# A change to a kernel

A Trainium2 kernel in Tile for eight cores. Each change is traced through the code before it is run; then its result is given, and at the end why.

## The inputs

From the reference program:

~~~python
kernel_name = 'mk_seq_postln_d1_jaxref_r8_14185c'
_drawn_inputs = setup_float32
def setup_float32(seed: int=0):
    np.random.seed(seed)
    _w = jnp.asarray
    def _L0_attn_setup():
        import jax, jax.numpy as jnp
        import numpy as np
        HIDDEN = 256
        NUM_HEADS = 16
        HEAD_SIZE = HIDDEN // NUM_HEADS
        SEQ = 256
        BATCH = 2
        def alibi_causal_bias(seq_len: int, num_heads: int) -> jnp.ndarray:
            i = jnp.arange(seq_len)[:, None]
            j = jnp.arange(seq_len)[None, :]
            dist = -(i - j).astype(jnp.float32)
            causal = jnp.where(j > i, -jnp.inf, 0.0)
            base = jnp.where(j > i, 0.0, dist) + causal
            if num_heads <= 8:
                slopes = jnp.asarray([1.0 / 2 ** k for k in range(num_heads)], jnp.float32)
            else:
                slopes = jnp.asarray([1.0 / 2 ** (k / 2) for k in range(num_heads)], jnp.float32)
            return slopes[None, :, None, None] * dist[None, None] * (j <= i)[None, None] + causal[None, None]
        key = jax.random.key(0)
        ks = jax.random.split(key, 3)
        sd = 1.0 / np.sqrt(HIDDEN)
        return {'x': jax.random.normal(ks[0], (BATCH, SEQ, HIDDEN), jnp.float32), 'Wqkv': jax.random.normal(ks[1], (HIDDEN, 3 * HIDDEN), jnp.float32) * sd, 'bqkv': jnp.zeros((3 * HIDDEN,), jnp.float32), 'Wo': jax.random.normal(ks[2], (HIDDEN, HIDDEN), jnp.float32) * sd, 'bo': jnp.zeros((HIDDEN,), jnp.float32)}
    _L0_attn_in = _L0_attn_setup()
    def _L0_ffn_setup():
        import jax, jax.numpy as jnp
        import numpy as np
        D_MODEL = 256
        D_EXPERT = 1024
        EPS = 1e-08
        def ternary_quant(w):
            scale = jnp.mean(jnp.abs(w)) + EPS
            q = jnp.clip(jnp.round(w / scale), -1.0, 1.0) * scale
            return w + jax.lax.stop_gradient(q - w)
        key = jax.random.key(0)
        k_x, k_up, k_gate, k_down = jax.random.split(key, 4)
        std_in = 1.0 / np.sqrt(D_MODEL)
        std_exp = 1.0 / np.sqrt(D_EXPERT)
        return {'x': jax.random.normal(k_x, (4, 256, D_MODEL), dtype=jnp.float32), 'W_up': jax.random.normal(k_up, (D_EXPERT, D_MODEL), dtype=jnp.float32) * std_in, 'W_gate': jax.random.normal(k_gate, (D_EXPERT, D_MODEL), dtype=jnp.float32) * std_in, 'W_down': jax.random.normal(k_down, (D_MODEL, D_EXPERT), dtype=jnp.float32) * std_exp}
    _L0_ffn_in = _L0_ffn_setup()
    _d = {'L0_attn_x': _L0_attn_in['x'], 'L0_attn_Wqkv': _L0_attn_in['Wqkv'], 'L0_attn_bqkv': _L0_attn_in['bqkv'], 'L0_attn_Wo': _L0_attn_in['Wo'], 'L0_attn_bo': _L0_attn_in['bo'], 'L0_ffn_W_up': _L0_ffn_in['W_up'], 'L0_ffn_W_gate': _L0_ffn_in['W_gate'], 'L0_ffn_W_down': _L0_ffn_in['W_down']}
    _x0 = _d['L0_attn_x']
    _d['L0_attn_x'] = jax.random.normal(jax.random.fold_in(jax.random.key(0), 1), (8, 512, 256), dtype=_x0.dtype)
    del _x0
    return _d
def setup_float32(seed=0):
    import zlib
    import numpy as np
    out = dict(_drawn_inputs(seed))
    spreads = {'L0_attn_bqkv': (0.0, 0.1), 'L0_attn_bo': (0.0, 0.1)}
    factors = {}
    for name, (base, spread) in spreads.items():
        noise = np.random.default_rng([zlib.crc32(name.encode()), seed]).standard_normal(out[name].shape)
        drawn = base * np.exp(spread * noise) if base else spread * noise
        out[name] = jnp.asarray(drawn.astype(out[name].dtype))
    for name, factor in factors.items():
        out[name] = (out[name] * factor).astype(out[name].dtype)
    return out
def setup_inputs():
    return {k: jnp.asarray(v).astype(jnp.bfloat16) for k, v in setup_float32(0).items()}
~~~

## The kernel

This version passes the check below.

~~~python
import ml_dtypes
import numpy as np
import concourse.bass as bass
from concourse import mybir
BF = mybir.dt.bfloat16
F32 = mybir.dt.float32
I32 = mybir.dt.int32
ACT = mybir.ActivationFunctionType
ALU = mybir.AluOpType
AX = mybir.AxisListType
ALL8 = ("core_a", "core_b", "hbm")
GROUP = [list(range(8))]
NH, HD, NT, D = 16, 16, 4, 256
def input_shard_spec():
    return {
        "L0_attn_x": (ALL8, None, None),
        "L0_ffn_W_up": (ALL8, None),
        "L0_ffn_W_gate": (ALL8, None),
        "L0_ffn_W_down": (None, ALL8),
    }
def _bf16_parts(v, n):
    parts, rest = [], np.float64(np.float32(v))
    for _ in range(n):
        p = np.float64(np.float32(rest).astype(ml_dtypes.bfloat16))
        parts.append(p)
        rest = rest - p
    return parts
def _aug_tables():
    pos = np.arange(512)
    mov = np.zeros((4, 512), np.float32)
    mov[0] = 1.0
    mov[1] = 1.0
    mov[2] = (pos // 256) * 256
    mov[3] = pos % 256
    sta = np.zeros((4, 2, 4, 4, 32), np.float32)
    for h in range(NH):
        c = _bf16_parts(4.0 * np.float32(1.0 / 2 ** (h / 2)), 3)
        t, r = h // 4, h % 4
        for k in range(3):
            for m in range(2):
                a = 16 + 2 * k + m
                sta[1, 0, t, r, a] = c[k]
                sta[2 + m, 1, t, r, a] = 1.0
                b = 22 + 2 * k + m
                sta[2 + m, 0, t, r, b] = -1.0
                sta[1, 1, t, r, b] = c[k]
            sta[1, 1, t, r, 28 + k] = 1.0
    return mov.astype(ml_dtypes.bfloat16), sta.reshape(4, 1024)[1:4].astype(ml_dtypes.bfloat16)
def kernel(tc, ins, outs):
    nc = tc.nc
    x, wqkv, bqkv = ins["L0_attn_x"], ins["L0_attn_Wqkv"], ins["L0_attn_bqkv"]
    wo, bo = ins["L0_attn_Wo"], ins["L0_attn_bo"]
    wup, wgate, wdown = ins["L0_ffn_W_up"], ins["L0_ffn_W_gate"], ins["L0_ffn_W_down"]
    out = outs[0]
    mov_np, sta_np = _aug_tables()
    mov_d = nc.inline_tensor(mov_np, name="augmov")
    sta_d = nc.inline_tensor(sta_np, name="augsta")
    ids = np.arange(128)
    tab_np = np.zeros((128, 256), np.float32)
    tab_np[:, 0:128] = np.eye(128)
    tab_np[:, 128:256] = np.where(ids[None, :] < ids[:, None], -1e30, 0.0)
    tab_d = nc.inline_tensor(tab_np.astype(ml_dtypes.bfloat16), name="tab")
    rm_np = np.zeros((128, 8), np.float32)
    for r in range(4):
        rm_np[r * 32:(r + 1) * 32, r] = 1.0
        rm_np[r * 32:r * 32 + 16, 4 + r] = 1.0
    rm_d = nc.inline_tensor(rm_np, name="rowmask")
    from contextlib import ExitStack
    with ExitStack() as ctx:
        const = ctx.enter_context(tc.tile_pool(name="const", bufs=1))
        work = ctx.enter_context(tc.tile_pool(name="work", bufs=2))
        ps = ctx.enter_context(tc.tile_pool(name="ps", bufs=1, space=bass.MemoryType.PSUM))
        x_sb = const.tile([128, NT, D], BF, name="x_sb")
        tab = const.tile([128, 256], BF, name="tab")
        idn, tri = tab[:, 0:128], tab[:, 128:256]
        w_sb = const.tile([128, 2, 768], BF, name="w_sb")
        wu_n = const.tile([128, 256], BF, name="wu_n")
        wg_n = const.tile([128, 256], BF, name="wg_n")
        wd_n = const.tile([128, 2, 128], BF, name="wd_n")
        mov = const.tile([128, 512], BF, name="mov")
        sta = const.tile([128, 1024], BF, name="sta")
        bvo = const.tile([128, 512], BF, name="bvo")
        rm = const.tile([128, 8], F32, name="rm")
        wo_sb = const.tile([128, 2, 256], BF, name="wo_sb")
        warm = const.tile([128, 512], BF, name="warm")
        wp = const.tile([128, 2, 32, 32], BF, name="wp")
        ones_col = const.tile([128, 1], F32, name="ones_col")
        ones_row = const.tile([1, 128], F32, name="ones_row")
        mhalf = const.tile([128, 1], F32, name="mhalf")
        v_sb = const.tile([128, NT, NH, 17], BF, name="v_sb")
        xT = const.tile([128, 2, 512], BF, name="xT")
        E = mybir.EngineType
        pre = ctx.enter_context(ExitStack())
        pre.enter_context(tc.manual_schedule(engines={E.PE, E.DVE, E.Activation, E.Pool, E.SP}))
        nc.sync.dma_start(out=x_sb[:, 0:2], in_=x[0, 0:256].rearrange("(t p) d -> p t d", p=128))
        nc.scalar.dma_start(out=tab[:], in_=tab_d[:, :])
        nc.sync.dma_start(out=x_sb[:, 2:4], in_=x[0, 256:512].rearrange("(t p) d -> p t d", p=128))
        nc.scalar.dma_start(out=w_sb[:], in_=wqkv[:, :].rearrange("(k p) c -> p k c", p=128))
        nc.vector.memset(warm[:], 0.0)
        nc.vector.memset(sta[:], 0.0)
        nc.vector.memset(mov[:], 0.0)
        nc.vector.memset(wp[:, :, :, 16:32], 0.0)
        nc.vector.memset(ones_col[:], 1.0)
        nc.vector.memset(ones_row[:], 1.0)
        nc.vector.memset(mhalf[:], -0.5)
        nc.gpsimd.memset(bvo[:], 0.0)
        nc.gpsimd.memset(v_sb[:, :, :, 16:17], 1.0)
        nc.sync.dma_start(out=mov[0:4, :], in_=mov_d[:, :])
        nc.scalar.dma_start(out=sta[1:4, :], in_=sta_d[:, :])
        nc.sync.dma_start(
            out=sta[0:1, :].rearrange("o (a b) -> o a b", b=32)[:, :, 0:16],
            in_=bqkv[0:512].rearrange("(o a b) -> o a b", o=1, b=16),
        )
        nc.sync.dma_start(out=wu_n[:], in_=wup[:, :])
        nc.scalar.dma_start(out=wg_n[:], in_=wgate[:, :])
        nc.sync.dma_start(out=wd_n[:], in_=wdown[:, :].rearrange("(k p) e -> p k e", p=128))
        nc.gpsimd.dma_start(out=bvo[0:1, 0:256], in_=bqkv[512:768].rearrange("(o d) -> o d", o=1))
        nc.gpsimd.dma_start(out=bvo[0:1, 256:512], in_=bo[:].rearrange("(o d) -> o d", o=1))
        nc.sync.dma_start(out=rm[:], in_=rm_d[:, :])
        nc.sync.dma_start(out=wo_sb[:], in_=wo[:, :].rearrange("(k p) c -> p k c", p=128))
        wps = ps.tile([128, 512], F32, name="wps", tag="o")
        for _ in range(7):
            nc.tensor.matmul(wps[:], lhsT=warm[:, 0:128], rhs=warm[:], start=True, stop=True)
        for half in range(2):
            tp = ps.tile([128, 2, 256], BF, name="tp", tag="m" if half else "y")
            for kt in range(2):
                for t in range(2):
                    nc.tensor.transpose(tp[:, kt, t * 128:(t + 1) * 128], x_sb[:, 2 * half + t, kt * 128:(kt + 1) * 128], idn)
            if half:
                for kt in range(2):
                    nc.vector.tensor_copy(wp[:, kt, :, 0:16], w_sb[:, kt, 0:512].rearrange("p (a b) -> p a b", b=16))
                nc.vector.tensor_copy(xT[:, :, 256:512], tp[:])
            else:
                nc.scalar.copy(xT[:, :, 0:256], tp[:])
        part = const.tile([128, 3], F32, name="part")
        junk = const.tile([128, 256], BF, name="junk")
        every = const.tile([1, 8, 3], F32, name="every")
        psum_s = const.tile([1, 3], F32, name="psum_s")
        tot = const.tile([128, 3], F32, name="tot")
        scl = const.tile([128, 3], F32, name="scl")
        thr = const.tile([128, 6], F32, name="thr")
        cy = const.tile([128, 2], F32, name="cy")
        mine = const.tile([128, 768], BF, name="mine")
        tern = const.tile([128, 2, 3, 256], BF, name="tern")
        wall = const.tile([128, 8, 768], BF, name="wall")
        qk = const.tile([128, 4, 2, 512], BF, name="qk")
        qbd = const.tile([128, 4, NT, 4, 128], BF, name="qbd")
        am = const.tile([128, 4, 2], F32, name="am")
        kT = lambda t, a, b: qk[:, t, 1, a:b]
        wn = (wu_n[:], wg_n[:], wd_n[:].rearrange("p k e -> p (k e)"))
        def gather(cc, n, dst, src):
            return cc.remote_dma_broadcast_einops(dst, src, remote_sem=cc.sems[n], repeat="R p f -> S p R f")
        def weight_sums():
            for m in range(3):
                nc.scalar.activation(junk[:], wn[m], ACT.Abs, accum_out=part[:, m:m + 1])
        def weight_totals():
            p3 = ps.tile([1, 3], F32, name="p3", tag="m")
            nc.tensor.matmul(p3[:], lhsT=ones_col[:], rhs=part[:], start=True, stop=True)
            nc.vector.tensor_copy(psum_s[:], p3[:])
            with tc.collective(replica_groups=GROUP, shared_outs=[every[:]], sems=1) as cc:
                inc = gather(cc, 0, every[:], psum_s[:])
                cc.wait_inc(cc.sems[0], inc, acquire=[every[:]])
        def weight_scales():
            p24 = ps.tile([128, 24], F32, name="p24", tag="m")
            nc.tensor.matmul(p24[:], lhsT=ones_row[:], rhs=every[:].rearrange("p r f -> p (r f)"), start=True, stop=True)
            nc.vector.tensor_reduce(tot[:], p24[:].rearrange("p (r f) -> p f r", f=3), AX.X, ALU.add)
        def weight_quant():
            n = 1.0 / (1024 * 256)
            nc.vector.tensor_scalar(thr[:, 3:6], tot[:], -0.5 * n, -0.5e-8, ALU.mult, ALU.add)
            nc.vector.tensor_scalar(thr[:, 0:3], tot[:], 0.5 * n, 0.5e-8, ALU.mult, ALU.add)
            nc.vector.tensor_scalar(scl[:], tot[:], n, 1e-8, ALU.mult, ALU.add)
            for m in range(3):
                nc.vector.tensor_scalar(tern[:, 0, m, :], wn[m], thr[:, m:m + 1], None, ALU.is_gt)
                nc.vector.tensor_scalar(tern[:, 1, m, :], wn[m], thr[:, 3 + m:4 + m], -1.0, ALU.is_lt, ALU.mult)
        def weight_turn():
            for m in range(3):
                pw = ps.tile([128, 256], F32, name="wt", tag=("y", "m", "g")[m])
                for k in range(2):
                    for sgn in range(2):
                        nc.tensor.matmul(pw[:, k * 128:(k + 1) * 128], lhsT=tern[:, sgn, m, k * 128:(k + 1) * 128], rhs=idn, start=sgn == 0, stop=sgn == 1)
                nc.scalar.copy(mine[:, m * 256:(m + 1) * 256], pw[:])
        tags = ["S", "u", "S", "g", "S", "o", "S", "u"]
        pqs = {}
        def project_aug(t):
            for which in range(2):
                o = which * 512 + t * 128
                pqs[t, which] = ps.tile([128, 512], F32, name="pq", tag=tags[2 * t + which], bufs=3 if which == 0 else 1)
                nc.tensor.matmul(pqs[t, which][:], lhsT=sta[:, o:o + 128], rhs=mov[:], start=True, stop=False)
        def project(t):
            for which in range(2):
                pq = pqs[t, which]
                for kt in range(2):
                    a = which * 16 + t * 4
                    nc.tensor.matmul(pq[:], lhsT=wp[:, kt, a:a + 4, :].rearrange("p a b -> p (a b)"), rhs=xT[:, kt, :], start=False, stop=kt == 1)
                nc.scalar.copy(qk[:, t, which, :], pq[:])
        def peak(t):
            nc.vector.tensor_reduce(am[:, t, :], qk[:, t], AX.X, ALU.max, apply_absolute_value=True)
        def spread(t, eng, heads=range(4)):
            for r in heads:
                eng.tensor_scalar(qbd[:, t, :, r, :], qk[:, t, 0, :].rearrange("p (a i) -> p a i", a=NT), rm[:, r:r + 1], None, ALU.mult)
        def values(t):
            pv = ps.tile([128, 256], F32, name="pv", tag="SuSg"[t] if t % 2 else "S", bufs=1 if t % 2 else 3)
            nc.tensor.matmul(pv[:], lhsT=mov[:, 0:128], rhs=bvo[:, 0:256], start=True, stop=False)
            for kt in range(2):
                nc.tensor.matmul(pv[:], lhsT=xT[:, kt, t * 128:(t + 1) * 128], rhs=w_sb[:, kt, 512:768], start=False, stop=kt == 1)
            nc.scalar.copy(v_sb[:, t, :, 0:16], pv[:].rearrange("p (h d) -> p h d", d=16))
        weight_sums()
        project_aug(0)
        project(0)
        spread(0, nc.vector)
        project_aug(1)
        weight_totals()
        project(1)
        peak(0)
        project_aug(2)
        weight_scales()
        project(2)
        weight_quant()
        peak(1)
        spread(1, nc.gpsimd, (0, 1))
        project_aug(3)
        project(3)
        peak(2)
        weight_turn()
        with tc.collective(replica_groups=GROUP, shared_outs=[wall[:]], sems=1) as cc:
            inc = gather(cc, 0, wall[:], mine[:])
            spread(1, nc.gpsimd, (2, 3))
            for t in range(NT):
                values(t)
            peak(3)
            amp = const.tile([128, 4, 1], F32, name="amp")
            nc.vector.tensor_tensor(amp[:], am[:, :, 0:1], am[:, :, 1:2], ALU.mult)
            prod = const.tile([128, 4, 4], F32, name="prod")
            nc.vector.tensor_tensor(prod[:], amp[:].to_broadcast([128, 4, 4]),
                                    rm[:, 4:8].rearrange("p (o r) -> p o r", o=1).to_broadcast([128, 4, 4]), ALU.mult)
            pb = ps.tile([1, 16], F32, name="pb", tag="o")
            nc.tensor.matmul(pb[:], lhsT=ones_col[:], rhs=prod[:].rearrange("p t r -> p (t r)"), start=True, stop=True)
            bnd = const.tile([1, 1], F32, name="bnd")
            nc.vector.tensor_reduce(bnd[:], pb[:], AX.X, ALU.max)
            flag = const.tile([1, 1], I32, name="flag")
            nc.vector.tensor_scalar(flag[:], bnd[:], 4.0 * 72.0, None, ALU.is_gt)
            cc.wait_inc(cc.sems[0], inc, acquire=[wall[:]])
        pre.close()
        unsafe = nc.values_load(flag[0:1, 0:1], min_val=0, max_val=1)
        with tc.If(unsafe > 0, preferred_fallthrough_block=False):
            mrow = const.tile([128, 4, 32], BF, name="mrow")
            nc.vector.memset(mrow[:], 0.0)
            for t in range(4):
                for it in range(NT):
                    n = (it + 1) * 128
                    mx = work.tile([128, 4], F32, name="mx")
                    for r in range(4):
                        sf = ps.tile([128, 512], F32, name="sf", tag="S", bufs=3)
                        qr = work.tile([128, 128], BF, name="qr")
                        nc.vector.tensor_scalar(qr[:], qk[:, t, 0, it * 128:n], rm[:, r:r + 1], None, ALU.mult)
                        nc.tensor.matmul(sf[:, 0:n], lhsT=qr[:], rhs=kT(t, 0, n), start=True, stop=False)
                        nc.tensor.matmul(sf[:, it * 128:n], lhsT=tri, rhs=idn, start=False, stop=True)
                        nc.vector.tensor_reduce(mx[:, r:r + 1], sf[:, 0:n], AX.X, ALU.max)
                    nc.vector.tensor_scalar(mx[:], mx[:], -1.0, None, ALU.mult)
                    for c in range(3):
                        nc.vector.tensor_copy(mrow[:, :, 28 + c], mx[:])
                        if c < 2:
                            nc.vector.tensor_tensor(mx[:], mx[:], mrow[:, :, 28 + c], ALU.subtract)
                    mt = ps.tile([128, 128], F32, name="mt", tag="m")
                    nc.tensor.matmul(mt[:], lhsT=mrow[:].rearrange("p a b -> p (a b)"), rhs=idn, start=True, stop=True)
                    nc.vector.tensor_tensor(qk[:, t, 0, it * 128:n], mt[:], qk[:, t, 0, it * 128:n], ALU.add)
            spread(0, nc.vector)
            spread(1, nc.vector)
        spread(2, nc.vector)
        spread(3, nc.vector)
        nc.vector.tensor_tensor(cy[:, 0:1], thr[:, 0:1], scl[:, 1:2], ALU.mult)
        nc.vector.tensor_tensor(cy[:, 1:2], cy[:, 0:1], scl[:, 2:3], ALU.mult)
        x1 = const.tile([128, NT, D], BF, name="x1")
        ob = const.tile([128, NT, D], BF, name="ob")
        def layernorm(s_ap, out_ap):
            st = work.tile([128, 6], F32, name="st")
            mv = work.tile([128, 2], F32, name="mv")
            nc.vector.bn_stats(st[:], s_ap)
            nc.vector.bn_aggr(mv[:], st[:])
            ve = work.tile([128, 1], F32, name="ve")
            nc.vector.tensor_scalar(ve[:], mv[:, 1:2], 1e-5, None, ALU.add)
            rs = work.tile([128, 1], F32, name="rs")
            nc.gpsimd.tensor_tensor(rs[:], ve[:], mhalf[:], ALU.pow)
            nc.vector.tensor_scalar(out_ap, s_ap, mv[:, 0:1], rs[:], ALU.subtract, ALU.mult)
        def transposed(src, name):
            pt = ps.tile([128, 2, 128], BF, name="tp2", tag="m")
            for k in range(2):
                nc.tensor.transpose(pt[:, k, :], src[:, k * 128:(k + 1) * 128], idn)
            t = work.tile([128, 2, 128], BF, name=name)
            nc.vector.tensor_copy(t[:], pt[:])
            return t
        def post(it, o_sb):
            y = ps.tile([128, D], F32, name="y1", tag="y")
            nc.tensor.matmul(y[:], lhsT=idn, rhs=x_sb[:, it, :], start=True, stop=False)
            nc.tensor.matmul(y[:], lhsT=mov[:, 0:128], rhs=bvo[:, 256:512], start=False, stop=False)
            oT = transposed(o_sb[:].rearrange("p h d -> p (h d)"), "oT")
            yield
            for k in range(2):
                nc.tensor.matmul(y[:], lhsT=oT[:, k, :], rhs=wo_sb[:, k, :], start=False, stop=k == 1)
            layernorm(y[:], x1[:, it, :])
            yield
            x1T = transposed(x1[:, it, :], "x1T")
            yield
            y = ps.tile([128, D], F32, name="y2", tag="y")
            nc.tensor.matmul(y[:], lhsT=idn, rhs=x1[:, it, :], start=True, stop=False)
            for half in range(2):
                u = ps.tile([128, 4, 128], F32, name="u", tag="u")
                g = ps.tile([128, 4, 128], F32, name="g", tag="g")
                for which, dst in enumerate((u, g)):
                    for e in range(4):
                        for k in range(2):
                            o = (2 * which + k) * 128
                            nc.tensor.matmul(dst[:, e, :], lhsT=wall[:, half * 4 + e, o:o + 128], rhs=x1T[:, k, :], start=k == 0, stop=k == 1)
                    yield
                th = work.tile([128, 512], BF, name="th")
                nc.scalar.activation(th[:], u[:].rearrange("p e i -> p (e i)"), ACT.Tanh, scale=thr[:, 0:1])
                hu = work.tile([128, 512], F32, name="hu")
                nc.vector.scalar_tensor_tensor(hu[:], th[:], 1.0, u[:].rearrange("p e i -> p (e i)"), ALU.add, ALU.mult)
                h = work.tile([128, 4, 128], BF, name="h")
                nc.vector.scalar_tensor_tensor(h[:].rearrange("p e i -> p (e i)"), hu[:], cy[:, 1:2], g[:].rearrange("p e i -> p (e i)"), ALU.mult, ALU.mult)
                yield
                for e in range(4):
                    nc.tensor.matmul(y[:], lhsT=h[:, e, :], rhs=wall[:, half * 4 + e, 512:768], start=False, stop=half == 1 and e == 3)
                yield
            layernorm(y[:], ob[:, it, :])
        recv = [const.tile([128, 8, D], BF, name=f"recv{it}") for it in range(NT)]
        order = [0, 1, 2, 3]
        with tc.collective(replica_groups=GROUP, shared_outs=[r[:] for r in recv], sems=4) as cc:
            incs = {}
            def finish(it, gen):
                for _ in gen:
                    pass
                incs[it] = gather(cc, it, recv[it][:], ob[:, it, :])
            steps = [(it, t, jt) for it in order for t in range(4) for jt in range(it + 1)]
            pend, running, o_ps = [], None, {}
            def pv_step(it, t, jt, p):
                if it not in o_ps:
                    o_ps[it] = ps.tile([128, NH, 17], F32, name="o_ps", tag="o")
                for r in range(4):
                    nc.tensor.matmul(o_ps[it][:, 4 * t + r, :], lhsT=p[:, r * 128:(r + 1) * 128], rhs=v_sb[:, jt, 4 * t + r, :],
                                     start=t == 0 and jt == 0 and r == 0, stop=t == 3 and jt == it and r == 3)
                if t == 3 and jt == it:
                    rec = work.tile([128, NH, 1], F32, name="rec")
                    nc.vector.reciprocal(rec[:], o_ps[it][:, :, 16:17])
                    o_sb = work.tile([128, NH, HD], BF, name="o_sb")
                    nc.vector.tensor_tensor(o_sb[:], o_ps[it][:, :, 0:16], rec[:].to_broadcast([128, NH, HD]), ALU.mult)
                    return o_sb
            def advance(item):
                nonlocal running
                o_sb = pv_step(*item)
                if o_sb is not None:
                    if running is not None:
                        finish(*running)
                    running = (item[0], post(item[0], o_sb))
            for it, t, jt in steps:
                s = ps.tile([128, 512], F32, name="s", tag="S", bufs=3)
                nc.tensor.matmul(s[:], lhsT=kT(t, jt * 128, (jt + 1) * 128), rhs=qbd[:, t, it, :, :].rearrange("p r i -> p (r i)"),
                                 start=True, stop=jt != it or t >= 2)
                if jt == it and t < 2:
                    nc.tensor.matmul(s[:], lhsT=idn, rhs=tri.rearrange("p (o i) -> p o i", o=1).to_broadcast([128, 4, 128]), start=False, stop=True)
                p = work.tile([128, 512], BF, name="p", bufs=6)
                nc.scalar.activation(p[:], s[:], ACT.Exp, scale=0.25)
                if jt == it and t >= 2:
                    pr = p[:].rearrange("p (r i) -> p r i", r=4)
                    nc.gpsimd.affine_select(pr, pr, [[0, 4], [1, 128]], ALU.is_ge, 0.0, base=0, channel_multiplier=-1)
                pend.append((it, t, jt, p))
                if len(pend) > 1:
                    advance(pend.pop(0))
                if running is not None:
                    next(running[1], None)
            while pend:
                advance(pend.pop(0))
            finish(*running)
            for it in order:
                cc.wait_inc(cc.sems[it], incs[it], acquire=[recv[it][:]])
        for n, it in enumerate(order):
            eng = nc.sync if n % 2 == 0 else nc.scalar
            eng.dma_start(out=out[:, it * 128:(it + 1) * 128, :].rearrange("r p f -> p r f"), in_=recv[it][:])
~~~

## The check

Each version is built for the chip and then run in the instruction-level simulator with its race detector on. The run must end, and the outputs must be finite and agree with the reference within bounds. A version can fail by a data race, a semaphore race, a deadlock, NaN or inf, wrong values, a read of memory that it has not written, or a refusal by the build. The simulator fills memory that was never written with NaN and refuses most reads of bytes that still belong to an earlier tile. Tile gives a tile its slot at its first write; tiles of one tag take their slots in the order in which the code first writes them, while other ready work may be reordered; a deadlock over slots is found when the kernel is built.

## Change 1, to the kernel above

~~~diff
--- before.py
+++ after.py
@@ -122,7 +122,7 @@
         for _ in range(7):
             nc.tensor.matmul(wps[:], lhsT=warm[:, 0:128], rhs=warm[:], start=True, stop=True)
         for half in range(2):
-            tp = ps.tile([128, 2, 256], BF, name="tp", tag="m" if half else "y")
+            tp = ps.tile([128, 2, 256], BF, name="tp", tag="y", bufs=2)
             for kt in range(2):
                 for t in range(2):
                     nc.tensor.transpose(tp[:, kt, t * 128:(t + 1) * 128], x_sb[:, 2 * half + t, kt * 128:(kt + 1) * 128], idn)
@@ -154,14 +154,14 @@
             for m in range(3):
                 nc.scalar.activation(junk[:], wn[m], ACT.Abs, accum_out=part[:, m:m + 1])
         def weight_totals():
-            p3 = ps.tile([1, 3], F32, name="p3", tag="m")
+            p3 = ps.tile([1, 3], F32, name="p3", tag="y", bufs=2)
             nc.tensor.matmul(p3[:], lhsT=ones_col[:], rhs=part[:], start=True, stop=True)
             nc.vector.tensor_copy(psum_s[:], p3[:])
             with tc.collective(replica_groups=GROUP, shared_outs=[every[:]], sems=1) as cc:
                 inc = gather(cc, 0, every[:], psum_s[:])
                 cc.wait_inc(cc.sems[0], inc, acquire=[every[:]])
         def weight_scales():
-            p24 = ps.tile([128, 24], F32, name="p24", tag="m")
+            p24 = ps.tile([128, 24], F32, name="p24", tag="y", bufs=2)
             nc.tensor.matmul(p24[:], lhsT=ones_row[:], rhs=every[:].rearrange("p r f -> p (r f)"), start=True, stop=True)
             nc.vector.tensor_reduce(tot[:], p24[:].rearrange("p (r f) -> p f r", f=3), AX.X, ALU.add)
         def weight_quant():
@@ -174,7 +174,7 @@
                 nc.vector.tensor_scalar(tern[:, 1, m, :], wn[m], thr[:, 3 + m:4 + m], -1.0, ALU.is_lt, ALU.mult)
         def weight_turn():
             for m in range(3):
-                pw = ps.tile([128, 256], F32, name="wt", tag=("y", "m", "g")[m])
+                pw = ps.tile([128, 256], F32, name="wt", tag=("y", "y", "g")[m], bufs=(2, 2, 1)[m])
                 for k in range(2):
                     for sgn in range(2):
                         nc.tensor.matmul(pw[:, k * 128:(k + 1) * 128], lhsT=tern[:, sgn, m, k * 128:(k + 1) * 128], rhs=idn, start=sgn == 0, stop=sgn == 1)
@@ -245,15 +245,19 @@
         with tc.If(unsafe > 0, preferred_fallthrough_block=False):
             mrow = const.tile([128, 4, 32], BF, name="mrow")
             nc.vector.memset(mrow[:], 0.0)
-            for t in range(4):
+            with tc.For_i(0, 4) as tv:
+                qt = work.tile([128, 512], BF, name="qt")
+                kt = work.tile([128, 512], BF, name="kt")
+                nc.vector.tensor_copy(qt[:], qk[:, bass.ds(tv, 1), 0, :].rearrange("p o i -> p (o i)"))
+                nc.vector.tensor_copy(kt[:], qk[:, bass.ds(tv, 1), 1, :].rearrange("p o i -> p (o i)"))
                 for it in range(NT):
                     n = (it + 1) * 128
                     mx = work.tile([128, 4], F32, name="mx")
                     for r in range(4):
                         sf = ps.tile([128, 512], F32, name="sf", tag="S", bufs=3)
                         qr = work.tile([128, 128], BF, name="qr")
-                        nc.vector.tensor_scalar(qr[:], qk[:, t, 0, it * 128:n], rm[:, r:r + 1], None, ALU.mult)
-                        nc.tensor.matmul(sf[:, 0:n], lhsT=qr[:], rhs=kT(t, 0, n), start=True, stop=False)
+                        nc.vector.tensor_scalar(qr[:], qt[:, it * 128:n], rm[:, r:r + 1], None, ALU.mult)
+                        nc.tensor.matmul(sf[:, 0:n], lhsT=qr[:], rhs=kt[:, 0:n], start=True, stop=False)
                         nc.tensor.matmul(sf[:, it * 128:n], lhsT=tri, rhs=idn, start=False, stop=True)
                         nc.vector.tensor_reduce(mx[:, r:r + 1], sf[:, 0:n], AX.X, ALU.max)
                     nc.vector.tensor_scalar(mx[:], mx[:], -1.0, None, ALU.mult)
@@ -261,15 +265,18 @@
                         nc.vector.tensor_copy(mrow[:, :, 28 + c], mx[:])
                         if c < 2:
                             nc.vector.tensor_tensor(mx[:], mx[:], mrow[:, :, 28 + c], ALU.subtract)
-                    mt = ps.tile([128, 128], F32, name="mt", tag="m")
+                    mt = ps.tile([128, 128], F32, name="mt", tag="y", bufs=2)
                     nc.tensor.matmul(mt[:], lhsT=mrow[:].rearrange("p a b -> p (a b)"), rhs=idn, start=True, stop=True)
-                    nc.vector.tensor_tensor(qk[:, t, 0, it * 128:n], mt[:], qk[:, t, 0, it * 128:n], ALU.add)
+                    nc.vector.tensor_tensor(qt[:, it * 128:n], mt[:], qt[:, it * 128:n], ALU.add)
+                nc.vector.tensor_copy(qk[:, bass.ds(tv, 1), 0, :].rearrange("p o i -> p (o i)"), qt[:])
             spread(0, nc.vector)
             spread(1, nc.vector)
         spread(2, nc.vector)
         spread(3, nc.vector)
         nc.vector.tensor_tensor(cy[:, 0:1], thr[:, 0:1], scl[:, 1:2], ALU.mult)
         nc.vector.tensor_tensor(cy[:, 1:2], cy[:, 0:1], scl[:, 2:3], ALU.mult)
+        order = [0, 1, 2, 3]
+        incs, post_cc = {}, []
         x1 = const.tile([128, NT, D], BF, name="x1")
         ob = const.tile([128, NT, D], BF, name="ob")
         def layernorm(s_ap, out_ap):
@@ -277,20 +284,18 @@
             mv = work.tile([128, 2], F32, name="mv")
             nc.vector.bn_stats(st[:], s_ap)
             nc.vector.bn_aggr(mv[:], st[:])
-            ve = work.tile([128, 1], F32, name="ve")
-            nc.vector.tensor_scalar(ve[:], mv[:, 1:2], 1e-5, None, ALU.add)
             rs = work.tile([128, 1], F32, name="rs")
-            nc.gpsimd.tensor_tensor(rs[:], ve[:], mhalf[:], ALU.pow)
+            nc.gpsimd.tensor_scalar(rs[:], mv[:, 1:2], 1e-5, -0.5, ALU.add, ALU.pow)
             nc.vector.tensor_scalar(out_ap, s_ap, mv[:, 0:1], rs[:], ALU.subtract, ALU.mult)
         def transposed(src, name):
-            pt = ps.tile([128, 2, 128], BF, name="tp2", tag="m")
+            pt = ps.tile([128, 2, 128], BF, name="tp2", tag="y", bufs=2)
             for k in range(2):
                 nc.tensor.transpose(pt[:, k, :], src[:, k * 128:(k + 1) * 128], idn)
             t = work.tile([128, 2, 128], BF, name=name)
             nc.vector.tensor_copy(t[:], pt[:])
             return t
         def post(it, o_sb):
-            y = ps.tile([128, D], F32, name="y1", tag="y")
+            y = ps.tile([128, D], F32, name="y1", tag="y", bufs=2)
             nc.tensor.matmul(y[:], lhsT=idn, rhs=x_sb[:, it, :], start=True, stop=False)
             nc.tensor.matmul(y[:], lhsT=mov[:, 0:128], rhs=bvo[:, 256:512], start=False, stop=False)
             oT = transposed(o_sb[:].rearrange("p h d -> p (h d)"), "oT")
@@ -301,11 +306,12 @@
             yield
             x1T = transposed(x1[:, it, :], "x1T")
             yield
-            y = ps.tile([128, D], F32, name="y2", tag="y")
-            nc.tensor.matmul(y[:], lhsT=idn, rhs=x1[:, it, :], start=True, stop=False)
+            hs = []
+            last = it == order[-1]
             for half in range(2):
-                u = ps.tile([128, 4, 128], F32, name="u", tag="u")
-                g = ps.tile([128, 4, 128], F32, name="g", tag="g")
+                tg = (dict(tag="S", bufs=3),) * 2 if last and half else (dict(tag="u"), dict(tag="g"))
+                u = ps.tile([128, 4, 128], F32, name="u", **tg[0])
+                g = ps.tile([128, 4, 128], F32, name="g", **tg[1])
                 for which, dst in enumerate((u, g)):
                     for e in range(4):
                         for k in range(2):
@@ -316,23 +322,23 @@
                 nc.scalar.activation(th[:], u[:].rearrange("p e i -> p (e i)"), ACT.Tanh, scale=thr[:, 0:1])
                 hu = work.tile([128, 512], F32, name="hu")
                 nc.vector.scalar_tensor_tensor(hu[:], th[:], 1.0, u[:].rearrange("p e i -> p (e i)"), ALU.add, ALU.mult)
-                h = work.tile([128, 4, 128], BF, name="h")
+                h = work.tile([128, 4, 128], BF, name="h", bufs=4)
                 nc.vector.scalar_tensor_tensor(h[:].rearrange("p e i -> p (e i)"), hu[:], cy[:, 1:2], g[:].rearrange("p e i -> p (e i)"), ALU.mult, ALU.mult)
+                hs.append(h)
                 yield
+            y = ps.tile([128, D], F32, name="y2", tag="y", bufs=2)
+            nc.tensor.matmul(y[:], lhsT=idn, rhs=x1[:, it, :], start=True, stop=False)
+            for half in range(2):
                 for e in range(4):
-                    nc.tensor.matmul(y[:], lhsT=h[:, e, :], rhs=wall[:, half * 4 + e, 512:768], start=False, stop=half == 1 and e == 3)
+                    nc.tensor.matmul(y[:], lhsT=hs[half][:, e, :], rhs=wall[:, half * 4 + e, 512:768], start=False, stop=half == 1 and e == 3)
                 yield
             layernorm(y[:], ob[:, it, :])
+            incs[it] = gather(post_cc[0], it, recv[it][:], ob[:, it, :])
         recv = [const.tile([128, 8, D], BF, name=f"recv{it}") for it in range(NT)]
-        order = [0, 1, 2, 3]
         with tc.collective(replica_groups=GROUP, shared_outs=[r[:] for r in recv], sems=4) as cc:
-            incs = {}
-            def finish(it, gen):
-                for _ in gen:
-                    pass
-                incs[it] = gather(cc, it, recv[it][:], ob[:, it, :])
+            post_cc.append(cc)
             steps = [(it, t, jt) for it in order for t in range(4) for jt in range(it + 1)]
-            pend, running, o_ps = [], None, {}
+            pend, running, o_ps = [], [], {}
             def pv_step(it, t, jt, p):
                 if it not in o_ps:
                     o_ps[it] = ps.tile([128, NH, 17], F32, name="o_ps", tag="o")
@@ -346,12 +352,13 @@
                     nc.vector.tensor_tensor(o_sb[:], o_ps[it][:, :, 0:16], rec[:].to_broadcast([128, NH, HD]), ALU.mult)
                     return o_sb
             def advance(item):
-                nonlocal running
                 o_sb = pv_step(*item)
                 if o_sb is not None:
-                    if running is not None:
-                        finish(*running)
-                    running = (item[0], post(item[0], o_sb))
+                    running.append(post(item[0], o_sb))
+            def step_posts():
+                for gen in list(running):
+                    if next(gen, True):
+                        running.remove(gen)
             for it, t, jt in steps:
                 s = ps.tile([128, 512], F32, name="s", tag="S", bufs=3)
                 nc.tensor.matmul(s[:], lhsT=kT(t, jt * 128, (jt + 1) * 128), rhs=qbd[:, t, it, :, :].rearrange("p r i -> p (r i)"),
@@ -366,11 +373,11 @@
                 pend.append((it, t, jt, p))
                 if len(pend) > 1:
                     advance(pend.pop(0))
-                if running is not None:
-                    next(running[1], None)
+                step_posts()
             while pend:
                 advance(pend.pop(0))
-            finish(*running)
+            while running:
+                step_posts()
             for it in order:
                 cc.wait_inc(cc.sems[it], incs[it], acquire=[recv[it][:]])
         for n, it in enumerate(order):
~~~

### Trace

1. The hunks, in order.
   - Preamble `tp`: tag `m`/`y` becomes `y` with `bufs=2`.
   - `p3`, `p24`, the first two `wt` tiles: tag `y`, `bufs=2`; the third `wt` stays on `g`.
   - Inside the If: `for t in range(4)` becomes `tc.For_i(0, 4)` with staging tiles `qt`, `kt` and dynamic slices of `qk`; `mt` moves to `y`.
   - `order`, `incs`, `post_cc` are defined earlier.
   - `layernorm`: `ve` is removed; one GpSimd `tensor_scalar` does add and pow.
   - `tp2`, `y1` go to `y`, `bufs=2`.
   - `post`: `y2` is opened after both halves; `h` gets 4 slots; the last post's second half takes `u`, `g` from tag `S`; the gather moves into the generator.
   - The driver: `running` becomes a list, `step_posts` replaces `finish`.

2. PSUM banks. Before: o 1, m 1, y 1, S 3, u 1, g 1, which is 8. After: o 1, y 2, S 3, u 1, g 1, which is again 8. Every tile left on these tags is at most 2 KiB per partition (`u` is 4·128·4 = 2048 bytes, `tp` is 2·256·2 = 1024). The Trainium skill's PSUM page gives 8 banks of 2 KiB, so the set fits exactly. No `tag="m"` remains.

3. Preamble on tag `y`, where engine order is fixed by `manual_schedule`. First writes run tp0, tp1, p3, p24, wt0, wt1. Can one wait on a later instruction?
   - p3 needs tp0 free: `nc.scalar.copy(xT[:, :, 0:256], tp[:])` stands earlier in the code.
   - p24 needs tp1 free: the DVE copy into `xT[:, :, 256:512]` also stands earlier.
   - wt0 needs p3 free: `tensor_copy(psum_s[:], p3[:])` is earlier. wt1 needs p24 free: the `tensor_reduce` into `tot` is earlier.
   - wt2 on `g` needs the `pq` of t=1, which `project(1)` already copied out.
   Every release precedes its waiter in code order, so no engine queue blocks itself.

4. The loop in the If. Who writes `qt` and `kt` before they are read? `tensor_copy(qt[:], qk[:, bass.ds(tv, 1), 0, :]...)` and its twin fill all 512 columns at the top of each trip. For `it` = 0 the read is `qt[:, 0:128]` and `kt[:, 0:128]`; for `it` = 3 it is `qt[:, 384:512]` and `kt[:, 0:512]`. Each chunk is read into `qr` before its own add, as before, and only that chunk is changed. The closing copy returns all 512 columns to `qk[:, tv, 0]`, with tv = 0 to 3 in bounds of dim 4. The dynamic dimension is a free one, so partitions still come from dim 0.

5. Does rebinding `kt` break anything? `kT` is a lambda over `qk`; `project` and `values` use their own local `kt`; no later kernel-level line reads the old loop integer. `mrow` is zeroed before the loop, and columns 28 to 30 are rewritten every trip for all four heads, so a trip inherits nothing. `mx` is written for r = 0..3 before use. Tile's default back edge is a full barrier, so trips do not overlap.

6. Is the branch taken? The bound sums 16 products of max|q| and max|k| against 288. With unit-scale q and k over 512 positions the maxima are a little over 3, so the sum is around 160 to 200. Probably not taken; by steps 4 and 5 the result would be the same anyway.

7. `nc.gpsimd.tensor_scalar(rs[:], mv[:, 1:2], 1e-5, -0.5, ALU.add, ALU.pow)`: operands are SBUF fp32, and GpSimd touches no PSUM. It computes (var + 1e-5)^-0.5, the same value as `ve` then `pow` with `mhalf`. Tile orders it after `bn_aggr` and before the DVE reader of `rs`.

8. The driver. A `yield` gives None, which is falsy, so `if next(gen, True)` keeps the generator; exhaustion gives True and removes it. The body after the last yield, `layernorm` and the gather, runs in that final call, so each `incs[it]` is set. Iteration uses `list(running)`, so removal is harmless. `while running` ends only when all four have gathered, before the `wait_inc` loop. `recv` and `post_cc[0]` exist before the first `next`. Each gather keeps its own semaphore `cc.sems[it]`.

9. Overlap of posts. Nexts per post: 1 y1 and oT, 2 wo and layernorm, 3 x1T, 4–6 half 0, 7–9 half 1, 10 y2 with half 0, 11 half 1, 12 layernorm and gather. Steps per `it` are 4, 8, 12, 16, and an item is consumed one step later, so posts start at steps 4, 12, 24 and in the drain after step 39. Post 0 covers steps 4–15, post 1 12–23, post 2 24–35. Only posts 0 and 1 overlap, in 12–15.

10. Can tag `y` deadlock there? Code order: step 12 writes y1(1), oT(1); step 13 writes y2(0); step 14 writes x1T(1).
   - oT(1) needs one slot beside y1(1); x1T(0) before it was freed by its copy.
   - y2(0) takes the slot of oT(1) after its DVE copy. y1(1) still lives, but needs only oT's SBUF copy.
   - x1T(1) waits for y1(1) or y2(0). The first ends at its layernorm; the second needs `hs` of post 0, already built from `u`, `g` and not from tag `y`.
   No cycle.

11. Tags `u`, `g`, `S`: post 0's last pair is written at steps 10 and 11, post 1's first at step 15, so pairs do not interleave. Post 3's half 1 puts `u` and `g` on `S` after every `s` has been written, and each `s` is freed by its Exp. Two of three slots suffice.

12. SBUF lifetimes. Both `h` of a post live until y2's matmuls; 4 slots hold two posts. `x1T` has 2 slots and at most two live copies. y2 starts with `start=True` on its own bank and is accumulated with `start=False` to a single stop at half 1, e 3, so no other group clears its bits. Growth is about 6 KiB against an ample margin.

13. Weighing: nothing followed leads to a failure. The riskiest new access is y2(0) sharing two `y` slots with y1(1), oT(1) and x1T(1); it closes because `y2` is opened only after `hs.append(h)` for both halves, so its release needs no further `y` slot. The residual doubt is the dynamic loop nested in the If. The forecast is a pass.

Verdict before the run: it passes the check (chance of passing: 83 in 100).

### Result

The version was refused by the build.

~~~text
AssertionError: tensor_scalar on nc.gpsimd: op0=add and op1=pow must each be one of bypass, add, subtract, mult, max, min, is_equal, is_gt, is_ge, is_le, is_lt, the Pool engine's TENSOR_SCALAR op set (neuron-cc: NCC_IXCG966 "Instruction engine check failed (Pool)"; a bit-vector op pair is a Vector-engine-only form there, NCC_IBIR766). not_equal and the bit-vector ops run on nc.vector.tensor_scalar; divide, pow, mod and abs_max on neither engine's tensor_scalar
~~~

## Trying a fix

The message rejects `tensor_scalar` on `nc.gpsimd` with op0=add and op1=pow: add is in the Pool engine's listed set, pow is not, and pow is on neither engine's `tensor_scalar`. The only line with that pair is `nc.gpsimd.tensor_scalar(rs[:], mv[:, 1:2], 1e-5, -0.5, ALU.add, ALU.pow)` in `layernorm`. The change made it by fusing the add into `ve` with the `tensor_tensor` power against `mhalf`. Step 7 checked memory and value, not the operations allowed. A repair must add 1e-5 in one instruction and raise to -0.5 in a form that builds. The passing kernel's pair does both; moving the fused form to `nc.vector` would also be refused. `mhalf` is still allocated and set. The `gpsimd` calls in `spread` use mult alone, which is listed.

~~~diff
--- before.py
+++ after.py
@@ -286,5 +286,7 @@
             nc.vector.bn_aggr(mv[:], st[:])
             rs = work.tile([128, 1], F32, name="rs")
-            nc.gpsimd.tensor_scalar(rs[:], mv[:, 1:2], 1e-5, -0.5, ALU.add, ALU.pow)
+            ve = work.tile([128, 1], F32, name="ve")
+            nc.vector.tensor_scalar(ve[:], mv[:, 1:2], 1e-5, None, ALU.add)
+            nc.gpsimd.tensor_tensor(rs[:], ve[:], mhalf[:], ALU.pow)
             nc.vector.tensor_scalar(out_ap, s_ap, mv[:, 0:1], rs[:], ALU.subtract, ALU.mult)
         def transposed(src, name):
~~~

Both instructions stand in the version that passed, so this refusal should go. The two `ve` slots are tiny, and each is released by the power that reads it. The refusal came before slots could be judged, so the dynamic loop inside the If and the two `y` slots shared by overlapping posts remain untested. The count of 8 PSUM banks and the order at steps 12 to 14 hold on recount, which favours a pass. Chance of passing: 85 in 100.

The patched version passed the check.

The run confirms that the refusal is gone and that the reworked tags and driver pass together. The loop in the If is built, but step 6 expects the branch not to be taken, and nothing printed shows that the run entered it, so the pass does not vouch for what the loop computes. The patched version was not run on a chip, and no hunk was run alone. The patch cures the fault. It gives up only the fused add and power, so `ve` and its `nc.vector` instruction return. The code shows no other `pow` to mend.

## Why change 1 failed

The build's message gives the rule that decides: both ops of a `tensor_scalar` on `nc.gpsimd` must belong to the set allowed for that instruction on that engine. The message names the instruction, the engine and the ops, and no memory, dtype or value of an operand. Before the change the power went through `nc.gpsimd.tensor_tensor` with the exponent in `mhalf`, and `tensor_scalar` on `nc.vector` did only the add. The build accepts both forms.

On a chip. The build refuses this version, so no program exists and nothing reaches a chip.

The trace in hindsight. Step 7 went wrong. It quoted the failing line and tested only "operands are SBUF fp32, and GpSimd touches no PSUM", then its arithmetic and its order among the other instructions. Step 13 inherited the gap: it named `y2(0)` as the riskiest access and the nested loop as the residual doubt, and neither caused the refusal.

The printed diff held a warning: the removed lines spent an extra tile, an extra instruction and the constant `mhalf` to reach `pow` through `tensor_tensor`, although one `tensor_scalar` with two ops would have been shorter. The move from one instruction to the other was never examined as such.

Step 6's estimate of the bound, "around 160 to 200", rests on unit-scale q and k, which the drawing of `x` and `Wqkv` suggests; it was not computed from the inputs, and the refusal does not turn on it.

Recounted, steps 2, 9 and 10 hold: 8 banks, posts starting at steps 4, 12 and 24 and in the drain, and no cycle on tag `y`.

To carry over. When a change writes a new `tensor_scalar`, alters its ops or moves it to another engine, check both of its ops against the set that this instruction allows on that engine, besides operand memory and dtype. An op that `tensor_tensor` takes there, as `pow` on `nc.gpsimd`, may be refused in `tensor_scalar`.
